# A change to a kernel

A Trainium2 kernel in raw Bass. Each change is traced through the code before it is run; then its result is given, and at the end why.

## The inputs

From the reference program:

~~~python
kernel_name = 'mk_lm_tower_d1_tok_ids512_r4_483175'
~~~

The reference program's inputs, by name, type and shape:

~~~text
x: int32 [2, 1024]
L0_tok_emb_table: float32 [125, 128]
L0_tok_conv_w: float32 [128, 4, 2]
L0_attn_Wq: float32 [512, 128]
L0_attn_Wk: float32 [512, 128]
L0_attn_Wv: float32 [512, 128]
L0_attn_Wo: float32 [128, 512]
L0_ffn_ln_g: float32 [128]
L0_ffn_ln_b: float32 [128]
L0_ffn_attn_w: float32 [128, 128]
L0_ffn_attn_b: float32 [128]
L0_ffn_gate_w: float32 [8, 128]
L0_ffn_fc1_w: float32 [8, 512, 128]
L0_ffn_fc1_b: float32 [8, 512]
L0_ffn_fc2_w: float32 [8, 128, 512]
L0_ffn_fc2_b: float32 [8, 128]
L0_ffn_next_w: float32 [128, 128]
L0_ffn_next_b: float32 [128]
~~~

## The kernel

This version passes the check below. Parts that the changes do not touch are left out, as marked.

~~~python
from contextlib import ExitStack
import concourse.bass as bass
from concourse import mybir
F32 = mybir.dt.float32
F32R = mybir.dt.float32r
BF16 = mybir.dt.bfloat16
I32 = mybir.dt.int32
ALU = mybir.AluOpType
ACT = mybir.ActivationFunctionType
AX = mybir.AxisListType
C = 128
B, S = 2, 1024
HEADS, D = 8, 64
PAIRS = HEADS // 2
STEPS = B * PAIRS
CHUNK = 128
NCH = B * S // CHUNK
KCH = S // CHUNK
GROUP = 4
NG = NCH // GROUP
E, HID = 8, 512
HC = HID // 128
TAPS = 2
EPS = 1e-5
SCALE = float(D) ** -0.5
BANK = 512
SLOTS = 3
POOL_ADDS = 4
MAXES = [("max", h, qc) for h in range(2) for qc in range(KCH)]
MAXES_IN = (0, 2, 3, 3, 2, 2, 2, 2)
assert sum(MAXES_IN) == len(MAXES)
PROLOGUE = ([(("q",), -2), (("k",), -2)] + [(item, -1) for item in MAXES]
            + [(("rows",), -1), (("q",), -1), (("k",), -1)])
def step_order(prepare):
    order = []
    for kc in range(KCH):
        at = sum(MAXES_IN[:kc])
        extra = MAXES[at:at + MAXES_IN[kc]] if prepare else []
        order += [("exp", kc, 0)] + extra[:1] + [("exp", kc, 1)] + extra[1:]
        if kc:
            order.append(("pv", kc - 1))
    if prepare:
        return order + [("q",), ("rows",), ("pv", KCH - 1), ("k",), ("den",)]
    return order + [("pv", KCH - 1), ("den",)]
ITEMS = len([i for i in step_order(True) if i[0] != "pv"])
assert ITEMS % SLOTS == 0
def numbered(prepare=True):
    n = 0
    for item in step_order(prepare):
        if item[0] == "pv":
            yield item, None
        else:
            yield item, n
            n += 1
def item_count(s, n):
    return s * ITEMS + (len(PROLOGUE) + n + 1)
def slot_of(n):
    return (len(PROLOGUE) + n) % SLOTS
def target(item, s):
    return s + {"q": 2, "k": 2, "max": 1, "rows": 1}.get(item[0], 0)
def parity(item, p):
    return 1 - p if item[0] in ("max", "rows") else p
def adds_before_reuse(kc):
    return kc - 1 if kc < 2 else max(kc - 2, 1)
def build(nc, x, emb, conv_w, wq, wk, wv, wo, ln_g, ln_b, attn_w, attn_b,
          fc1_w, fc1_b, fc2_w, fc2_b, next_w, next_b, out):
    VOCAB = emb.shape[0]
    with ExitStack() as ctx:
        def sem(name):
            return ctx.enter_context(nc.semaphore(name))
        def sb(name, shape, dt=F32, scope=ctx):
            return scope.enter_context(nc.sbuf_tensor(name, shape, dt))
        slots = [ctx.enter_context(nc.psum_tensor(f"slot{i}", [128, 2 * BANK], F32)) for i in range(SLOTS)]
        acc_o = ctx.enter_context(nc.psum_tensor("acc_o", [128, 2 * BANK], F32))
        def bank(k):
            t = slots[k // 2] if k < 2 * SLOTS else acc_o
            return t[:, (k % 2) * BANK:(k % 2 + 1) * BANK]
        ident = sb("ident", [128, 128])
        ones32 = sb("ones32", [128, 32])
        iota_i = sb("iota_i", [128, 1], I32)
        iota_f = sb("iota_f", [128, 1])
        eps = sb("eps", [128, 1])
        group_mask = sb("group_mask", [128, 32])
        chunk_mask = sb("chunk_mask", [KCH, KCH, CHUNK], BF16)
        woT = sb("woT", [128, PAIRS, C])
        small = sb("small", [128, 2 * C + 43])
        next_b_row = sb("next_b_row", [128, C])
        stats = sb("stats", [128, GROUP, 6])
        mv = sb("mv", [128, GROUP, 2])
        std = sb("std", [128, GROUP])
        rstd = sb("rstd", [128, GROUP])
        residual = sb("residual", [128, NCH, C])
        attn_out = sb("attn_out", [128, STEPS, S])
        v_all = sb("v_all", [128, STEPS, KCH, 2 * D])
        with ExitStack() as front:
# ... lines 96 to 104 left out
            raw_bias = sb("raw_bias", [43, C], F32, front)
        with ExitStack() as att:
            sums = [sb(f"sums{h}", [128, S], F32, att) for h in range(2)]
            den_sb = sb("den_sb", [128, BANK], F32, att)
            den_flat = sb("den_flat", [128, 2 * S // 128], F32, att)
            inv_flat = sb("inv_flat", [128, 2 * S // 128], F32, att)
            inv_sb = sb("inv_sb", [128, S], F32, att)
            o_sb = sb("o_sb", [128, S], F32, att)
            wqk = sb("wqk", [C, PAIRS, 2, 2 * D], F32, att)
            xR = sb("xR", [C, B * S], F32R, att)
            xL = sb("xL", [C, B * S], F32R, att)
            w_stR = sb("w_stR", [C, 2, 2 * D], F32R, att)
            w_stL = sb("w_stL", [C, 2, 2 * D], F32R, att)
            q_full = [[sb(f"q_full{p}{h}", [128, S], F32R, att) for h in range(2)] for p in range(2)]
            q_max = [[sb(f"q_max{p}{h}", [128, S], F32R, att) for h in range(2)] for p in range(2)]
            k_round = [[sb(f"k_round{p}{h}", [128, S], F32R, att) for h in range(2)] for p in range(2)]
            k_rest = [[sb(f"k_rest{p}{h}", [128, S], F32R, att) for h in range(2)] for p in range(2)]
            v_st = [sb(f"v_st{p}", [128, KCH, 2 * D], F32, att) for p in range(2)]
            probs = [[sb(f"probs{h}{i}", [128, S], F32, att) for i in range(2)] for h in range(2)]
            maxes = [sb(f"maxes{h}", [128, KCH], F32, att) for h in range(2)]
        fc1T = sb("fc1T", [128, E, HC, C])
        fc2T = sb("fc2T", [128, E, HC, C])
        normed2 = sb("normed2", [128, NCH, C])
        h1n = sb("h1n", [128, NCH, C])
        normT = [sb(f"normT{i}", [128, BANK]) for i in range(2)]
        xaT = sb("xaT", [C, B * S])
        hidT = [sb(f"hidT{i}", [128, HC, B * CHUNK]) for i in range(2)]
        yT = [sb(f"yT{i}", [C, B * CHUNK]) for i in range(2)]
        z_pre = [sb(f"z_pre{i}", [128, B, C]) for i in range(2)]
        z_act = [sb(f"z_act{i}", [128, B, C]) for i in range(2)]
# ... lines 135 to 138 left out
        PAD = 2 * NCH * C
# ... lines 140 to 144 left out
        FCN = E * HC * C
# ... lines 146 to 153 left out
        out_stored = [sem("out_stored_even"), sem("out_stored_odd")]
        zeroed, consts_made = sem("zeroed"), sem("consts_made")
        iota_cast, onehot_made, diag_made = sem("iota_cast"), sem("onehot_made"), sem("diag_made")
        turned, tables_sb, folded_ready, folded_sb = sem("turned"), sem("tables_sb"), sem("folded_ready"), sem("folded_sb")
        weights_sb, wv_rest, small_sb = sem("weights_sb"), sem("wv_rest"), sem("small_sb")
        conv_filled, h0_made, residual_made = sem("conv_filled"), sem("h0_made"), sem("residual_made")
        xt_filled, x_rounded, x_rest = sem("xt_filled"), sem("x_rounded"), sem("x_rest")
        v_filled, v_even_sb, v_odd_sb = sem("v_filled"), sem("v_even_sb"), sem("v_odd_sb")
        ln_stats, ln_aggr, ln_std, ln_rstd, ln_out = (sem(n) for n in ("ln_stats", "ln_aggr", "ln_std", "ln_rstd", "ln_out"))
        pads_made = sem("pads_made")
        filled = sem("filled")
        pv_done = sem("pv_done")
        exped = sem("exped")
        rounded = sem("rounded")
        doubled = sem("doubled")
        split = sem("split")
        maxed = sem("maxed")
        rows_made = sem("rows_made")
        summed = [sem("summed_a"), sem("summed_b")]
        den_copied = sem("den_copied")
        o_copied = sem("o_copied")
        den_spread = sem("den_spread")
        inverted = sem("inverted")
        inv_stored = sem("inv_stored")
        inv_loaded = sem("inv_loaded")
        normalised = sem("normalised")
        w_staged = sem("w_staged")
        v_staged = sem("v_staged")
# ... lines 182 to 186 left out
        def release(item, s):
            kind, v = item[0], target(item, s)
            if kind == "exp":
                return exped, s * 2 * KCH + (2 * item[1] + item[2] + 1)
            if kind in "qk":
                return split, v * 4 + (2 if kind == "q" else 4)
            if kind == "max":
                return maxed, v * 2 * KCH + (KCH * item[1] + item[2] + 1)
            if kind == "rows":
                return rows_made, v * 2 + 2
            return den_copied, s + 1
        inv_dram = nc.dram_tensor("inv_scratch", [128, 2 * S // 128], F32, kind="Internal").ap()
        out_d = out.rearrange("b (e p) c -> e p b c", p=CHUNK)
        block = ctx.enter_context(nc.Block())
        @block.sync
        def _(sp):
            for b in range(B):
                sp.dma_start(ids[:, b * S:(b + 1) * S], x[b:b + 1, :].partition_broadcast(VOCAB)
                             .rearrange("p a n -> p (a n)")).then_inc(ids_loaded, 16)
            sp.dma_start(raw_w[:, 2], wv.rearrange("(r p) c -> p r c", p=128)).then_inc(w_loaded, 16)
            sp.dma_start(raw_wo, wo.rearrange("c (r e) -> c r e", e=128)).then_inc(w_loaded, 16)
            sp.dma_start(raw_small[:, 0, :], attn_w).then_inc(small_loaded, 16)
            sp.dma_start(raw_small[:, 1, :], next_w).then_inc(small_loaded, 16)
            sp.dma_start(raw_bias[0:32, :], fc1_b.rearrange("e (r p) -> (e r) p", p=128)).then_inc(small_loaded, 16)
            sp.dma_start(raw_bias[32:40, :], fc2_b).then_inc(small_loaded, 16)
            for i, vec in enumerate((ln_g, ln_b, attn_b)):
                sp.dma_start(raw_bias[40 + i:41 + i, :], vec.rearrange("(a c) -> a c", a=1)).then_inc(small_loaded, 16)
            sp.dma_start(next_b_row[:, :], next_b.rearrange("(a c) -> a c", a=1).partition_broadcast(128)
                         .rearrange("p a c -> p (a c)")).then_inc(small_loaded, 16)
            def spread(s):
                sp.wait_ge(den_copied, s + 1)
                sp.dma_start(den_flat[:, :], den_sb[0:128:32, :]).then_inc(den_spread, 16)
                sp.wait_ge(inverted, s + 1)
                sp.dma_start(inv_dram[:, :], inv_flat[:, :]).then_inc(inv_stored, 16)
                sp.wait_ge(inv_stored, s * 16 + 16)
                for h in range(2):
                    sp.dma_start(inv_sb[h * D:(h + 1) * D, :],
                                 inv_dram[h * 64:(h + 1) * 64, :].rearrange("(a p) n -> a (p n)", a=1)
                                 .partition_broadcast(D).rearrange("p a n -> p (a n)")).then_inc(inv_loaded, 16)
            spread(0)
            with sp.Fori(1, STEPS - 2, 2) as it:
                spread(it)
                spread(it + 1)
            sp.wait_ge(v_staged, STEPS)
            for e in range(0, E, 2):
                sp.dma_start(raw_fc1[:, e:e + 2], fc1_w[e:e + 2].rearrange("e (r p) c -> p e r c", p=128)).then_inc(fc_loaded, 16)
                sp.dma_start(raw_fc2[:, e:e + 2], fc2_w[e:e + 2].rearrange("e d (r c) -> d e r c", c=C)).then_inc(fc_loaded, 16)
            spread(STEPS - 1)
            for e in range(E):
                sp.wait_ge(out_made, e + 1)
                sp.dma_start(out_d[e], out_sb[e % 2][:, :, :]).then_inc(out_stored[e % 2], 16)
            for stored in out_stored:
                sp.wait_ge(stored, 16 * E // 2)
        @block.tensor
        def _(pe):
# ... lines 242 to 256 left out
            pe.wait_ge(tables_sb, 2)
            pe.matmul(bank(7)[0:VOCAB, 0:TAPS * C], embT[:, :], convT[:, :], start=True, stop=True).then_inc(folded_ready, 1)
            pe.wait_ge(small_loaded, 16 * 8)
            for i in range(2):
# ... lines 261 to 277 left out
            for g in range(NG):
# ... lines 279 to 285 left out
                for j in range(GROUP):
                    last = pe.transpose(bank(2 + g % 2)[:, j * CHUNK:(j + 1) * CHUNK], x1[:, g * GROUP + j, :], ident[:, :])
                last.then_inc(xt_filled, 1)
                if g + 2 < NG:
                    conv(g + 2)
                pe.wait_ge(x_rest, g + 1)
                for j in range(GROUP):
                    t = g * GROUP + j
                    if t >= 4:
                        pe.wait_ge((v_even_sb, v_odd_sb)[t % 2], (t - 4) // 2 + 1)
                    rows = slice(t * CHUNK, (t + 1) * CHUNK)
                    for i, (xs, ws) in enumerate(((xR, wvR), (xL, wvR), (xR, wvL))):
                        last = pe.matmul(bank(4 + t % 4), xs[:, rows], ws[:, :], start=(i == 0), stop=(i == 2))
                    last.then_inc(v_filled, 1)
            def prep_item(item, slot, p, v, token0):
                kind = item[0]
                if kind in "qk":
                    if kind == "q":
                        pe.wait_ge(w_staged, v * 2 + 2)
                    w = "qk".index(kind)
                    for half in range(2):
                        cols = bass.ds(token0 + half * BANK, BANK)
                        for i, (ws, xs) in enumerate(((w_stR, xR), (w_stL, xR), (w_stR, xL))):
                            last = pe.matmul(slot[:, half * BANK:(half + 1) * BANK], ws[:, w, :], xs[:, cols],
                                             start=(i == 0), stop=(i == 2))
                elif kind == "max":
                    _, h, qc = item
                    if h == 0 and qc == 0:
                        pe.wait_ge(doubled, v * 4 + 2)
                        pe.wait_ge(split, v * 4 + 4)
                    for half in range(2):
                        cols = slice(half * BANK, (half + 1) * BANK)
                        last = pe.matmul(slot[:, cols], q_full[p][h][:, qc * CHUNK:(qc + 1) * CHUNK],
                                         k_round[p][h][:, cols], start=True, stop=True)
                else:
                    pe.wait_ge(maxed, v * 2 * KCH + 2 * KCH)
                    for h in range(2):
                        last = pe.transpose(slot[0:KCH, h * BANK:h * BANK + CHUNK], maxes[h][:, :], ident[:, :])
                last.then_inc(filled, 1)
            def pe_step(s, p, prepare, s_is_first=False):
                token0 = (((s + 2) // PAIRS) % B) * S if prepare else 0
                if s_is_first:
                    earlier = PROLOGUE
                else:
                    earlier = [(i, s - 1) for i, n in numbered(True) if n is not None]
                emptied = [release(i, es) for i, es in earlier[-SLOTS:]]
                for item, n in numbered(prepare):
                    if n is None:
                        kc = item[1]
                        pe.wait_ge(exped, s * 2 * KCH + (2 * kc + 2))
                        if kc == 0:
                            pe.wait_ge(v_staged, s + 1)
                            if not s_is_first:
                                pe.wait_ge(o_copied, s)
                        for half in range(2):
                            cols = slice(half * BANK, (half + 1) * BANK)
                            for h in range(2):
                                last = pe.matmul(acc_o[h * D:(h + 1) * D, cols], v_st[p][:, kc, h * D:(h + 1) * D],
                                                 probs[h][kc % 2][:, cols], start=(kc == 0), stop=(kc == KCH - 1))
                        last.then_inc(pv_done, 1)
                        continue
                    slot = slots[slot_of(n)]
                    pe.wait_ge(*emptied[n])
                    emptied.append(release(item, s))
                    if item[0] == "exp":
                        _, kc, h = item
                        if kc == 0:
                            pe.wait_ge(doubled, s * 4 + 4)
                            pe.wait_ge(rows_made, s * 2 + (h + 1))
                        keys = slice(kc * CHUNK, (kc + 1) * CHUNK)
                        for i, (ks, qs) in enumerate(((k_round, q_full), (k_rest, q_max))):
                            for half in range(2):
                                cols = slice(half * BANK, (half + 1) * BANK)
                                last = pe.matmul(slot[:, cols], ks[p][h][:, keys], qs[p][h][:, cols],
                                                 start=(i == 0), stop=(i == 1))
                        last.then_inc(filled, 1)
                    elif item[0] == "den":
                        for h in range(2):
                            pe.wait_ge(summed[h], (s + 1) * (KCH - 1))
                        for h in range(2):
                            for half in range(2):
                                quad = 32 * (2 * h + half)
                                last = pe.matmul(slot[quad:quad + 32, 0:BANK], ones32[:, :],
                                                 sums[h][:, half * BANK:(half + 1) * BANK], start=True, stop=True)
                        last.then_inc(filled, 1)
                    else:
                        prep_item(item, slot, parity(item, p), target(item, s), token0)
            pe.wait_ge(v_even_sb, NCH // 2)
            pe.wait_ge(v_odd_sb, NCH // 2)
            pe.wait_ge(pads_made, 1)
            emptied = []
            for n, (item, s) in enumerate(PROLOGUE):
                if n >= SLOTS:
                    pe.wait_ge(*emptied[n - SLOTS])
                emptied.append(release(item, s))
                prep_item(item, slots[n % SLOTS], target(item, s) % 2, target(item, s), 0)
            pe_step(0, 0, True, s_is_first=True)
            with pe.Fori(1, STEPS - 2, 2) as it:
# ... lines 384 to 386 left out
            def fct(k):
                if k >= 4:
                    pe.wait_ge((fct_even_sb, fct_odd_sb)[k % 2], (k - 4) // 2 + 1)
                pe.wait_ge(fc_loaded, 16 * 2 * E // 2)
                raw = raw_fc1 if k % 2 == 0 else raw_fc2
                for r in range(HC):
                    last = pe.transpose(bank(k % 4)[:, r * C:(r + 1) * C], raw[:, k // 2, r, :], ident[:, :])
                last.then_inc(fct_filled, 1)
# ... lines 395 to 426 left out
            def hidden(e):
                if e == 0:
                    pe.wait_ge(fct_even_sb, E)
                    pe.wait_ge(fct_odd_sb, E)
                    pe.wait_ge(xa_made, NG)
                if e >= SLOTS:
                    pe.wait_ge(hid_made, HC * (e - SLOTS + 1))
                toks = xaT[:, :].rearrange("c (b n) -> c b n", b=B)[:, :, e * CHUNK:(e + 1) * CHUNK]
                slot = slots[e % SLOTS][:, :].rearrange("p (r b n) -> p r b n", r=HC, b=B)
                for r in range(HC):
                    last = pe.matmul(slot[:, r], fc1T[:, e, r, :], toks, start=True, stop=True)
                last.then_inc(hid_filled, 1)
            def second(e):
                pe.wait_ge(hid_made, HC * (e + 1))
                if e >= 2:
                    pe.wait_ge(z_biased, e - 1)
                for r in range(HC):
                    last = pe.matmul(acc_o[:, (e % 2) * BANK:(e % 2) * BANK + B * CHUNK], fc2T[:, e, r, :],
                                     hidT[e % 2][:, r, :], start=(r == 0), stop=(r == HC - 1))
                last.then_inc(y_filled, 1)
            def third(e):
                pe.wait_ge(y_made, e + 1)
                for b in range(B):
                    o = (e % 2) * BANK + B * CHUNK + b * C
                    last = pe.matmul(acc_o[:, o:o + C], yT[e % 2][:, b * CHUNK:(b + 1) * CHUNK], next_wT,
                                     start=True, stop=True)
                last.then_inc(z_filled, 1)
# ... lines 454 to 461 left out
        def _(act):
# ... lines 463 to 466 left out
            for w in range(2):
                act.wait_ge(turned, 2 + w)
                src = bank(1 + w).rearrange("c (r n) -> c r n", n=128)
                act.copy(wqk[:, :, w, :], src).then_inc(weights_sb, 1)
            act.wait_ge(turned, 4)
            act.copy(wvR[:, :], bank(3)).then_inc(weights_sb, 2)
            act.wait_ge(turned, 5)
            act.copy(woT[:, :, :], bank(4).rearrange("p (r c) -> p r c", c=C)).then_inc(weights_sb, 2)
            def ln_sqrt(n):
                act.wait_ge(ln_aggr, GROUP * (n + 1))
                act.activation(std[:, :], mv[:, :, 1], ACT.Sqrt, bias=eps[:, 0:1]).then_inc(ln_std, 1)
            def relu(g):
                act.wait_ge(conv_filled, g + 1)
                act.activation(h0[:, g * GROUP:(g + 1) * GROUP, :],
                               bank(g % 2).rearrange("p (t c) -> p t c", c=C), ACT.Relu).then_inc(h0_made, 1)
# ... lines 482 to 484 left out
            for g in range(NG):
                ln_sqrt(g)
                act.wait_ge(xt_filled, g + 1)
                act.copy(xR[:, g * BANK:(g + 1) * BANK], bank(2 + g % 2)).then_inc(x_rounded, 1)
                if g + 2 < NG:
                    relu(g + 2)
                for j in range(0, GROUP, 2):
                    b, kc = divmod(g * GROUP + j, KCH)
                    act.wait_ge(v_filled, g * GROUP + j + 1)
                    act.copy(v_all[:, b * PAIRS:(b + 1) * PAIRS, kc, :],
                             bank(4 + j).rearrange("p (r d) -> p r d", r=PAIRS)).then_inc(v_even_sb, 1)
            def act_item(item, count, slot, p, s, first):
                kind = item[0]
                if kind == "exp":
                    _, kc, h = item
                    act.wait_ge(filled, count)
                    if not (first and kc < 2):
                        act.wait_ge(pv_done, s * KCH + (kc - 1))
                        act.wait_ge(summed[h], s * (KCH - 1) + adds_before_reuse(kc))
                    act.activation(probs[h][kc % 2][:, :], slot[:, :], ACT.Exp, scale=SCALE).then_inc(exped, 1)
                elif kind in "qk":
                    act.wait_ge(filled, count)
                    for h in range(2):
                        act.copy((q_full if kind == "q" else k_round)[p][h][0:D, :],
                                 slot[h * D:(h + 1) * D, :]).then_inc(rounded, 1)
                elif kind == "den":
                    act.wait_ge(pv_done, s * KCH + KCH)
                    if not first:
                        act.wait_ge(normalised, s)
                    act.copy(o_sb[:, :], acc_o[:, :]).then_inc(o_copied, 1)
                    act.wait_ge(filled, count)
                    act.copy(den_sb[:, :], slot[:, 0:BANK]).then_inc(den_copied, 1)
            def second_copies(kind, p, v):
                act.wait_ge(rounded, v * 4 + (2 if kind == "q" else 4))
                for h in range(2):
                    if kind == "q":
                        act.copy(q_max[p][h][0:D, :], q_full[p][h][0:D, :].bitcast(F32)).then_inc(doubled, 1)
                    else:
                        act.copy(k_round[p][h][D:128, :], k_round[p][h][0:D, :].bitcast(F32)).then_inc(doubled, 1)
            def act_step(s, p, prepare, first=False):
                for item, n in numbered(prepare):
                    if prepare and item == ("exp", 1, 0):
                        second_copies("k", 1 - p, s + 1)
                    if prepare and item == ("pv", 3):
                        second_copies("q", 1 - p, s + 1)
                    if n is not None:
                        act_item(item, item_count(s, n), slots[slot_of(n)], parity(item, p), s, first)
            act.wait_ge(pads_made, 1)
            for n, (item, s) in enumerate(PROLOGUE):
                act_item(item, n + 1, slots[n % SLOTS], target(item, s) % 2, s, True)
                if n == 1:
                    second_copies("k", 0, 0)
                    second_copies("q", 0, 0)
            act_step(0, 0, True, first=True)
            with act.Fori(1, STEPS - 2, 2) as it:
                act_step(it, 1, True)
                act_step(it + 1, 0, True)
            act_step(STEPS - 1, 1, False)
            def fct_copy(k):
                act.wait_ge(fct_filled, k + 1)
                if k == 0:
                    act.wait_ge(normalised, STEPS)
                act.copy(fc1T[:, k // 2, :, :], bank(k % 4).rearrange("p (r c) -> p r c", c=C)).then_inc(fct_even_sb, 1)
            def norm_t(g):
                act.wait_ge(nt_filled, g + 1)
                if g >= 2:
                    act.wait_ge(xa_filled, g - 1)
                act.activation(normT[g % 2][:, :], bank(4 + g), ACT.Identity, bias=b_col, scale=g_col).then_inc(normT_made, 1)
            def xa_copy(g):
                act.wait_ge(xa_filled, g + 1)
                act.activation(xaT[:, g * BANK:(g + 1) * BANK], bank(4 + g), ACT.Identity, bias=attn_b_col).then_inc(xa_made, 1)
            act.wait_ge(o_copied, STEPS)
            for what, i in (("ln", 0), ("fct", 0), ("fct", 2), ("ln", 1), ("fct", 4), ("fct", 6), ("nt", 0),
# ... lines 558 to 583 left out
        def _(dve):
# ... lines 585 to 588 left out
            for t in range(TAPS):
                dve.tensor_tensor(conv_diag[:, t, :].rearrange("o (g i) -> o g i", i=4),
                                  conv_sb[:, :, t].unsqueeze(1).broadcast_to([C, 32, 4]),
                                  group_mask[:, :].unsqueeze(2).broadcast_to([C, 32, 4]), ALU.mult).then_inc(diag_made, 1)
            dve.wait_ge(iota_cast, 1)
            dve.wait_ge(ids_loaded, 16 * B)
# ... lines 595 to 606 left out
            def layernorm(n, src, dst):
# ... lines 608 to 617 left out
                for j in range(GROUP):
                    dve.tensor_scalar(dst[:, j, :], src[:, j, :], mv[:, j, 0:1], rstd[:, j:j + 1],
                                      ALU.subtract, ALU.mult).then_inc(ln_out, 1)
            for g in range(NG):
                own = slice(g * GROUP, (g + 1) * GROUP)
                dve.wait_ge(h0_made, g + 1)
                layernorm(g, h0[:, own, :], x1[:, own, :])
                dve.wait_ge(x_rounded, g + 1)
                dve.tensor_tensor(xL[:, g * BANK:(g + 1) * BANK], bank(2 + g % 2),
                                  xR[:, g * BANK:(g + 1) * BANK].bitcast(F32), ALU.subtract).then_inc(x_rest, 1)
                for j in range(1, GROUP, 2):
                    b, kc = divmod(g * GROUP + j, KCH)
                    dve.wait_ge(v_filled, g * GROUP + j + 1)
                    dve.tensor_copy(v_all[:, b * PAIRS:(b + 1) * PAIRS, kc, :],
                                    bank(4 + j).rearrange("p (r d) -> p r d", r=PAIRS)).then_inc(v_odd_sb, 1)
            def stage_w(v):
                src = wqk[:, v % PAIRS, :, :]
                dve.tensor_copy(w_stR[:, :, :], src).then_inc(w_staged, 1)
                dve.wait_ge(w_staged, v * 2 + 1)
                dve.tensor_tensor(w_stL[:, :, :], src, w_stR[:, :, :].bitcast(F32), ALU.subtract).then_inc(w_staged, 1)
            def dve_item(item, count, slot, p, s):
                kind = item[0]
                if kind == "exp":
                    _, kc, h = item
                    if h == 1 and kc >= POOL_ADDS:
                        dve.wait_ge(exped, s * 2 * KCH + (2 * kc + 1))
                        dve.wait_ge(summed[0], s * (KCH - 1) + (kc - 1))
                        dve.tensor_tensor(sums[0][:, :], sums[0][:, :], probs[0][kc % 2][:, :], ALU.add).then_inc(summed[0], 1)
                elif kind in "qk":
                    whole = q_full if kind == "q" else k_round
                    for h in range(2):
                        rest = q_full[p][h][D:128, :] if kind == "q" else k_rest[p][h][0:D, :]
                        dve.wait_ge(rounded, target(item, s) * 4 + (h + (1 if kind == "q" else 3)))
                        dve.tensor_tensor(rest, slot[h * D:(h + 1) * D, :], whole[p][h][0:D, :].bitcast(F32),
                                          ALU.subtract).then_inc(split, 1)
                elif kind == "max":
                    _, h, qc = item
                    dve.wait_ge(filled, count)
                    dve.reduce_max(maxes[h][:, qc:qc + 1], slot[:, :], AX.X).then_inc(maxed, 1)
                elif kind == "rows":
                    dve.wait_ge(filled, count)
                    for h in range(2):
                        dve.tensor_tensor(q_max[p][h][D:D + KCH, :].rearrange("c (a n) -> c a n", a=KCH),
                                          slot[0:KCH, h * BANK:h * BANK + CHUNK].unsqueeze(1)
                                          .broadcast_to([KCH, KCH, CHUNK]),
                                          chunk_mask[:, :, :], ALU.mult).then_inc(rows_made, 1)
            def invert(s):
                dve.wait_ge(den_spread, s * 16 + 16)
                dve.reciprocal(inv_flat[:, :], den_flat[:, :]).then_inc(inverted, 1)
            def stage_v(v, p):
                dve.tensor_copy(v_st[p][:, :, :], v_all[:, v, :, :]).then_inc(v_staged, 1)
            def dve_step(s, p, prepare, first=False):
                for item, n in numbered(prepare):
                    if item == ("pv", 0):
                        if not first:
                            invert(s - 1)
                        if prepare:
                            if not first:
                                dve.wait_ge(pv_done, s * KCH)
                            stage_v(s + 1, 1 - p)
                    if n is not None:
                        dve_item(item, item_count(s, n), slots[slot_of(n)], parity(item, p), s)
                    if item == ("max", 0, 2):
                        stage_w(s + 2)
            dve.wait_ge(pads_made, 1)
            dve.wait_ge(v_even_sb, NCH // 2)
            dve.wait_ge(v_odd_sb, NCH // 2)
            stage_v(0, 0)
            stage_w(0)
            for n, (item, s) in enumerate(PROLOGUE):
                dve_item(item, n + 1, slots[n % SLOTS], target(item, s) % 2, s)
                if item == ("max", 0, 2):
                    stage_w(1)
            dve_step(0, 0, True, first=True)
            with dve.Fori(1, STEPS - 2, 2) as it:
                dve_step(it, 1, True)
                dve_step(it + 1, 0, True)
            dve_step(STEPS - 1, 1, False)
            invert(STEPS - 1)
            def fct_copy(k):
                dve.wait_ge(fct_filled, k + 1)
                if k == 1:
                    dve.wait_ge(normalised, STEPS)
                dve.tensor_copy(fc2T[:, k // 2, :, :], bank(k % 4).rearrange("p (r c) -> p r c", c=C)).then_inc(fct_odd_sb, 1)
# ... lines 702 to 712 left out
            for e in range(E + 1):
                if e < E:
                    dve.wait_ge(y_filled, e + 1)
                    dve.tensor_scalar(yT[e % 2][:, :], acc_o[:, (e % 2) * BANK:(e % 2) * BANK + B * CHUNK],
                                      fc2_b_col[:, e:e + 1], None, ALU.add).then_inc(y_made, 1)
                if e >= 1:
                    i = (e - 1) % 2
                    dve.wait_ge(z_filled, e)
                    if e >= 3:
                        dve.wait_ge(z_made, e - 2)
                    dve.tensor_tensor(z_pre[i][:, :, :],
                                      acc_o[:, i * BANK + B * CHUNK:(i + 1) * BANK].rearrange("p (b c) -> p b c", b=B),
                                      next_b_row[:, :].unsqueeze(1).broadcast_to([128, B, C]), ALU.add).then_inc(z_biased, 1)
        @block.gpsimd
        def _(pool):
            pool.memset(ident[:, :], 0.0).then_inc(zeroed, 1)
            pool.memset(chunk_mask[:, :, :], 0.0).then_inc(zeroed, 1)
            pool.memset(group_mask[:, :], 1.0).then_inc(zeroed, 1)
            pool.memset(ones32[:, :], 1.0)
            pool.memset(eps[:, :], EPS)
            pool.iota(iota_i[:, :], pattern=[[0, 1]], base=0, channel_multiplier=1)
            pool.wait_ge(zeroed, 3)
            pool.affine_select(out=group_mask[:, :], in_=group_mask[:, :], compare_op=ALU.is_ge, fill=0.0, base=0,
                               pattern=[[-4, 32]], channel_multiplier=1).then_inc(zeroed, 1)
            pool.wait_ge(zeroed, 4)
            pool.affine_select(out=group_mask[:, :], in_=group_mask[:, :], compare_op=ALU.is_ge, fill=0.0, base=3,
                               pattern=[[4, 32]], channel_multiplier=-1)
            pool.affine_select(out=ident[:, :], in_=ident[:, :], compare_op=ALU.not_equal, fill=1.0, base=0,
                               pattern=[[-1, 128]], channel_multiplier=1).then_inc(consts_made, 1)
            pool.affine_select(out=chunk_mask[:, :, :], in_=chunk_mask[:, :, :], compare_op=ALU.not_equal, fill=-1.0, base=0,
                               pattern=[[-1, KCH], [0, CHUNK]], channel_multiplier=1)
            for p in range(2):
                for h in range(2):
                    pool.memset(q_max[p][h][:, :].bitcast(F32), 0.0)
                    last = pool.memset(k_rest[p][h][:, :].bitcast(F32), 1.0)
            last.then_inc(pads_made, 1)
            for g in range(NG):
                own = slice(g * GROUP, (g + 1) * GROUP)
                pool.wait_ge(ln_out, GROUP * (g + 1))
                pool.wait_ge(onehot_made, B + 1)
                pool.tensor_tensor(residual[:, own, :], h0[:, own, :], x1[:, own, :], ALU.add).then_inc(residual_made, 1)
            def normalise(s):
                pool.wait_ge(inv_loaded, s * 32 + 32)
                pool.tensor_tensor(attn_out[:, s, :], o_sb[:, :], inv_sb[:, :], ALU.mult).then_inc(normalised, 1)
            def pool_step(s, p, prepare, first=False):
                for kc in range(1, KCH):
                    if kc == 6 and not first:
                        normalise(s - 1)
                    for h in range(2):
                        if h == 0 and kc >= POOL_ADDS:
                            continue
                        pool.wait_ge(exped, s * 2 * KCH + (2 * kc + h + 1))
                        if kc == 1 and not first:
                            pool.wait_ge(den_copied, s)
                        if kc > 1:
                            pool.wait_ge(summed[h], s * (KCH - 1) + (kc - 1))
                        before = probs[h][0] if kc == 1 else sums[h]
                        pool.tensor_tensor(sums[h][:, :], before[:, :], probs[h][kc % 2][:, :], ALU.add).then_inc(summed[h], 1)
            pool_step(0, 0, True, first=True)
            with pool.Fori(1, STEPS - 2, 2) as it:
                pool_step(it, 1, True)
                pool_step(it + 1, 0, True)
            pool_step(STEPS - 1, 1, False)
            normalise(STEPS - 1)
            h1 = residual[:, :, :].rearrange("p (b e) c -> p b e c", b=B)
            for e in range(E):
                pool.wait_ge(z_made, e + 1)
                if e >= 2:
                    pool.wait_ge(out_stored[e % 2], 16 * (e // 2))
                pool.tensor_tensor(out_sb[e % 2][:, :, :], z_act[e % 2][:, :, :], h1[:, :, e, :], ALU.add).then_inc(out_made, 1)
_INS = ["x", "L0_tok_emb_table", "L0_tok_conv_w", "L0_attn_Wq", "L0_attn_Wk", "L0_attn_Wv", "L0_attn_Wo",
        "L0_ffn_ln_g", "L0_ffn_ln_b", "L0_ffn_attn_w", "L0_ffn_attn_b", "L0_ffn_fc1_w", "L0_ffn_fc1_b",
        "L0_ffn_fc2_w", "L0_ffn_fc2_b", "L0_ffn_next_w", "L0_ffn_next_b"]
_OUT = ((2, 1024, 128), "float32")
def kernel(**inputs):
# ... lines 788 to 792 left out
    for name in _INS:
        a = np.ascontiguousarray(inputs[name])
        arrays[f"in_{name}"] = a
        args.append(nc.dram_tensor(f"in_{name}", a.shape, mybir.dt.from_np(a.dtype), kind="ExternalInput").ap())
    args.append(nc.dram_tensor("out_h", _OUT[0], mybir.dt.from_np(np.dtype(_OUT[1])), kind="ExternalOutput").ap())
# ... lines 798 to 801 left out
~~~

## The check

Each version is built for the chip and then run in the instruction-level simulator with its race detector on. The run must end, and the outputs must be finite and agree with the reference within bounds. A version can fail by a data race, a semaphore race, a deadlock, NaN or inf, wrong values, a read of memory that it has not written, or a refusal by the build. The simulator fills memory that was never written with NaN and refuses most reads of bytes that still belong to an earlier tile.

## Change 1, to the kernel above

~~~diff
--- before.py
+++ after.py
@@ -3,7 +3,6 @@
 from concourse import mybir
 F32 = mybir.dt.float32
 F32R = mybir.dt.float32r
-BF16 = mybir.dt.bfloat16
 I32 = mybir.dt.int32
 ALU = mybir.AluOpType
 ACT = mybir.ActivationFunctionType
@@ -81,7 +80,6 @@
         iota_f = sb("iota_f", [128, 1])
         eps = sb("eps", [128, 1])
         group_mask = sb("group_mask", [128, 32])
-        chunk_mask = sb("chunk_mask", [KCH, KCH, CHUNK], BF16)
         woT = sb("woT", [128, PAIRS, C])
         small = sb("small", [128, 2 * C + 43])
         next_b_row = sb("next_b_row", [128, C])
@@ -122,6 +120,7 @@
             v_st = [sb(f"v_st{p}", [128, KCH, 2 * D], F32, att) for p in range(2)]
             probs = [[sb(f"probs{h}{i}", [128, S], F32, att) for i in range(2)] for h in range(2)]
             maxes = [sb(f"maxes{h}", [128, KCH], F32, att) for h in range(2)]
+            neg_max = sb("neg_max", [KCH, 2, CHUNK], F32R, att)
         fc1T = sb("fc1T", [128, E, HC, C])
         fc2T = sb("fc2T", [128, E, HC, C])
         normed2 = sb("normed2", [128, NCH, C])
@@ -165,10 +164,12 @@
         pv_done = sem("pv_done")
         exped = sem("exped")
         rounded = sem("rounded")
-        doubled = sem("doubled")
+        k_doubled = sem("k_doubled")
+        q_doubled = [sem("q_doubled_even"), sem("q_doubled_odd")]
         split = sem("split")
         maxed = sem("maxed")
         rows_made = sem("rows_made")
+        rows_loaded = sem("rows_loaded")
         summed = [sem("summed_a"), sem("summed_b")]
         den_copied = sem("den_copied")
         o_copied = sem("o_copied")
@@ -193,7 +194,7 @@
             if kind == "max":
                 return maxed, v * 2 * KCH + (KCH * item[1] + item[2] + 1)
             if kind == "rows":
-                return rows_made, v * 2 + 2
+                return rows_made, v + 1
             return den_copied, s + 1
         inv_dram = nc.dram_tensor("inv_scratch", [128, 2 * S // 128], F32, kind="Internal").ap()
         out_d = out.rearrange("b (e p) c -> e p b c", p=CHUNK)
@@ -223,10 +224,29 @@
                     sp.dma_start(inv_sb[h * D:(h + 1) * D, :],
                                  inv_dram[h * 64:(h + 1) * 64, :].rearrange("(a p) n -> a (p n)", a=1)
                                  .partition_broadcast(D).rearrange("p a n -> p (a n)")).then_inc(inv_loaded, 16)
-            spread(0)
+            def double(p, v):
+                sp.wait_ge(rounded, v * 4 + 4)
+                for h in range(2):
+                    sp.dma_start(k_round[p][h][D:128, :].bitcast(F32), k_round[p][h][0:D, :].bitcast(F32)).then_inc(k_doubled, 16)
+                for h in range(2):
+                    sp.dma_start(q_max[p][h][0:D, :].bitcast(F32), q_full[p][h][0:D, :].bitcast(F32)).then_inc(q_doubled[p], 16)
+            def max_rows(p, v):
+                sp.wait_ge(rows_made, v + 1)
+                for h in range(2):
+                    sp.dma_start(q_max[p][h][D:D + 1, :].bitcast(F32).rearrange("a (c n) -> a c n", c=KCH),
+                                 neg_max[:, h, :].bitcast(F32)).then_inc(rows_loaded, 16)
+            def sp_step(s, p):
+                max_rows(1 - p, s + 1)
+                double(p, s + 2)
+                spread(s)
+            sp.wait_ge(pads_made, 1)
+            double(0, 0)
+            max_rows(0, 0)
+            double(1, 1)
+            sp_step(0, 0)
             with sp.Fori(1, STEPS - 2, 2) as it:
-                spread(it)
-                spread(it + 1)
+                sp_step(it, 1)
+                sp_step(it + 1, 0)
             sp.wait_ge(v_staged, STEPS)
             for e in range(0, E, 2):
                 sp.dma_start(raw_fc1[:, e:e + 2], fc1_w[e:e + 2].rearrange("e (r p) c -> p e r c", p=128)).then_inc(fc_loaded, 16)
@@ -311,7 +331,7 @@
                 elif kind == "max":
                     _, h, qc = item
                     if h == 0 and qc == 0:
-                        pe.wait_ge(doubled, v * 4 + 2)
+                        pe.wait_ge(k_doubled, v * 32 + 32)
                         pe.wait_ge(split, v * 4 + 4)
                     for half in range(2):
                         cols = slice(half * BANK, (half + 1) * BANK)
@@ -350,8 +370,8 @@
                     if item[0] == "exp":
                         _, kc, h = item
                         if kc == 0:
-                            pe.wait_ge(doubled, s * 4 + 4)
-                            pe.wait_ge(rows_made, s * 2 + (h + 1))
+                            pe.wait_ge(q_doubled[p], (s - p) * 16 + 32)
+                            pe.wait_ge(rows_loaded, s * 32 + 32)
                         keys = slice(kc * CHUNK, (kc + 1) * CHUNK)
                         for i, (ks, qs) in enumerate(((k_round, q_full), (k_rest, q_max))):
                             for half in range(2):
@@ -514,27 +534,13 @@
                     act.copy(o_sb[:, :], acc_o[:, :]).then_inc(o_copied, 1)
                     act.wait_ge(filled, count)
                     act.copy(den_sb[:, :], slot[:, 0:BANK]).then_inc(den_copied, 1)
-            def second_copies(kind, p, v):
-                act.wait_ge(rounded, v * 4 + (2 if kind == "q" else 4))
-                for h in range(2):
-                    if kind == "q":
-                        act.copy(q_max[p][h][0:D, :], q_full[p][h][0:D, :].bitcast(F32)).then_inc(doubled, 1)
-                    else:
-                        act.copy(k_round[p][h][D:128, :], k_round[p][h][0:D, :].bitcast(F32)).then_inc(doubled, 1)
             def act_step(s, p, prepare, first=False):
                 for item, n in numbered(prepare):
-                    if prepare and item == ("exp", 1, 0):
-                        second_copies("k", 1 - p, s + 1)
-                    if prepare and item == ("pv", 3):
-                        second_copies("q", 1 - p, s + 1)
                     if n is not None:
                         act_item(item, item_count(s, n), slots[slot_of(n)], parity(item, p), s, first)
             act.wait_ge(pads_made, 1)
             for n, (item, s) in enumerate(PROLOGUE):
                 act_item(item, n + 1, slots[n % SLOTS], target(item, s) % 2, s, True)
-                if n == 1:
-                    second_copies("k", 0, 0)
-                    second_copies("q", 0, 0)
             act_step(0, 0, True, first=True)
             with act.Fori(1, STEPS - 2, 2) as it:
                 act_step(it, 1, True)
@@ -635,7 +641,7 @@
                 dve.tensor_copy(w_stR[:, :, :], src).then_inc(w_staged, 1)
                 dve.wait_ge(w_staged, v * 2 + 1)
                 dve.tensor_tensor(w_stL[:, :, :], src, w_stR[:, :, :].bitcast(F32), ALU.subtract).then_inc(w_staged, 1)
-            def dve_item(item, count, slot, p, s):
+            def dve_item(item, count, slot, p, s, first=False):
                 kind = item[0]
                 if kind == "exp":
                     _, kc, h = item
@@ -656,18 +662,21 @@
                     dve.reduce_max(maxes[h][:, qc:qc + 1], slot[:, :], AX.X).then_inc(maxed, 1)
                 elif kind == "rows":
                     dve.wait_ge(filled, count)
-                    for h in range(2):
-                        dve.tensor_tensor(q_max[p][h][D:D + KCH, :].rearrange("c (a n) -> c a n", a=KCH),
-                                          slot[0:KCH, h * BANK:h * BANK + CHUNK].unsqueeze(1)
-                                          .broadcast_to([KCH, KCH, CHUNK]),
-                                          chunk_mask[:, :, :], ALU.mult).then_inc(rows_made, 1)
+                    if not first:
+                        dve.wait_ge(rows_loaded, target(item, s) * 32)
+                    dve.tensor_scalar(neg_max[:, :, :], slot[0:KCH, :].rearrange("c (h n) -> c h n", h=2)[:, :, 0:CHUNK],
+                                      -1.0, None, ALU.mult).then_inc(rows_made, 1)
             def invert(s):
                 dve.wait_ge(den_spread, s * 16 + 16)
                 dve.reciprocal(inv_flat[:, :], den_flat[:, :]).then_inc(inverted, 1)
             def stage_v(v, p):
                 dve.tensor_copy(v_st[p][:, :, :], v_all[:, v, :, :]).then_inc(v_staged, 1)
             def dve_step(s, p, prepare, first=False):
-                for item, n in numbered(prepare):
+                items = list(numbered(prepare))
+                if prepare:
+                    q, rows = (next(i for i, (item, _) in enumerate(items) if item == (kind,)) for kind in ("q", "rows"))
+                    items[q], items[rows] = items[rows], items[q]
+                for item, n in items:
                     if item == ("pv", 0):
                         if not first:
                             invert(s - 1)
@@ -685,7 +694,7 @@
             stage_v(0, 0)
             stage_w(0)
             for n, (item, s) in enumerate(PROLOGUE):
-                dve_item(item, n + 1, slots[n % SLOTS], target(item, s) % 2, s)
+                dve_item(item, n + 1, slots[n % SLOTS], target(item, s) % 2, s, True)
                 if item == ("max", 0, 2):
                     stage_w(1)
             dve_step(0, 0, True, first=True)
@@ -726,21 +735,18 @@
         @block.gpsimd
         def _(pool):
             pool.memset(ident[:, :], 0.0).then_inc(zeroed, 1)
-            pool.memset(chunk_mask[:, :, :], 0.0).then_inc(zeroed, 1)
             pool.memset(group_mask[:, :], 1.0).then_inc(zeroed, 1)
             pool.memset(ones32[:, :], 1.0)
             pool.memset(eps[:, :], EPS)
             pool.iota(iota_i[:, :], pattern=[[0, 1]], base=0, channel_multiplier=1)
-            pool.wait_ge(zeroed, 3)
+            pool.wait_ge(zeroed, 2)
             pool.affine_select(out=group_mask[:, :], in_=group_mask[:, :], compare_op=ALU.is_ge, fill=0.0, base=0,
                                pattern=[[-4, 32]], channel_multiplier=1).then_inc(zeroed, 1)
-            pool.wait_ge(zeroed, 4)
+            pool.wait_ge(zeroed, 3)
             pool.affine_select(out=group_mask[:, :], in_=group_mask[:, :], compare_op=ALU.is_ge, fill=0.0, base=3,
                                pattern=[[4, 32]], channel_multiplier=-1)
             pool.affine_select(out=ident[:, :], in_=ident[:, :], compare_op=ALU.not_equal, fill=1.0, base=0,
                                pattern=[[-1, 128]], channel_multiplier=1).then_inc(consts_made, 1)
-            pool.affine_select(out=chunk_mask[:, :, :], in_=chunk_mask[:, :, :], compare_op=ALU.not_equal, fill=-1.0, base=0,
-                               pattern=[[-1, KCH], [0, CHUNK]], channel_multiplier=1)
             for p in range(2):
                 for h in range(2):
                     pool.memset(q_max[p][h][:, :].bitcast(F32), 0.0)
~~~

### Trace

1. Hunks in order.
- Names: BF16 and `chunk_mask` (2048 B) go; `neg_max` [8,2,128] F32R (1024 B) joins `att`.
- Semaphores: `doubled` becomes `k_doubled` and `q_doubled[2]`; `rows_loaded` is new; the rows release becomes `rows_made, v + 1`.
- SP gets `double`, `max_rows`, `sp_step`.
- PE: the max item waits on `k_doubled`, exp kc 0 on `q_doubled[p]` and `rows_loaded`.
- ACT loses `second_copies`.
- DVE: rows is one `tensor_scalar` into `neg_max`; q and rows are swapped in `dve_step`; `first` is added.
- Pool: the `chunk_mask` work goes; `zeroed` waits become 2 and 3.

2. Space. Permanent: 780 (ident, ones32, iotas, eps, group_mask) + 2048 + 1196 + 512 + 160 + 8192 + 32768 + 32768 = 78424 B. `att`: sums to inv_sb 14464, o_sb 4096, wqk 4096, xR/xL 16384, w_st 2048, q_full, q_max, k_round, k_rest 65536, v_st 8192, probs 16384, maxes 64, neg_max 1024 = 132288. Total 210712, below about 212,800, and 1024 less than before. It fits.

3. Is the single maximum row the right arithmetic? `k_rest` rows 64 to 127 are 1.0 and `q_max` is zeroed there. Row 64 receives neg_max[c,h,n] at column c*128+n, so each query gets -max once. Before, eight masked rows summed to the same. The values hold.

4. Operands. `slot[0:KCH, :]` viewed [8,2,512] and cut to [8,2,128] reads PSUM into SBUF on DVE, one PSUM input: legal. The row DMA has 8×128 elements on both sides, the destination's partition dim being size 1, so no later dim steps partitions. Shapes differ in form only, as for `den_flat` from `den_sb[0:128:32]`. Both sides are bitcast to F32, so there is no cast on HWDGE. The copied bits were already rounded by ACT or DVE.

5. Pool constants. Two counted memsets give `zeroed` 2, the first select 3, then the wait for 3. The second select is ordered after the first. Closed.

6. Can other increments meet the `k_doubled` wait? Two DMAs per v give v*32+32. double(v+1) needs `rounded` (v+1)*4+4, from k(v+1), which PE issues after max(v), where it waited for v*32+32. For v=0 the prologue has the maxes before the second q and k; for s=3 the maxes for 4 precede k for 5. Closed.

7. `q_doubled[p]`: s=0 waits 32, s=2 waits 64, s=1 waits 32, s=7 waits 6*16+32 = 128, the fourth pair of parity 1 (v=1,3,5,7). double(s+2) follows k(s+2), which follows exp(s, 0) on PE. Parity 1's early double(1,1) has its own semaphore. Closed.

8. `rows_loaded`: exp in step s waits 32(s+1); rows for s+1 is produced later. DVE waits target*32 before rewriting `neg_max`, which covers the preceding row DMAs: step 0 waits 32, step 6 waits 224. The prologue has no earlier reader. Closed.

9. Does the DVE swap deadlock? The tail on PE is max6, exp71, max7, q, rows, k, den. Rows needs exp71's slot, k needs max7's, den needs q's `split`. PE can fill rows without q being released, so DVE may take rows first. The tuples keep their n, so counts are right, and q still precedes k in `split`. Closed.

10. Does SP block? sp_step(0) does max_rows(1,1), double(0,2) and spread(0). Spread waits `inverted` 1, given at pv 0 of step 1. Step 1's first exps need rows_loaded 64 and its maxes k_doubled 96, both issued before spread(0). Step 6 needs `rounded` 8*4+4 = 36: the prologue gives 8 and steps 0 to 6 give 28, so 36 is reached. No hang.

11. Overwrites inside the loop. double(p, s+2) writes `k_round[p][64:]` and `q_max[p][0:64]` after k(s+2) filled, hence after all exps of s, since matmuls complete in program order. ACT's next write of `q_full[p]` and `k_round[p]` follows PE's waits on those DMAs. `max_rows` writes only row 64. SP waits `pads_made` before its first write. Closed while each double has a consumer.

12. Which doubles have none? sp_step(6, 0) calls double(0, 8). Its `k_doubled` value 288 would be waited for by maxes for v=8, but step 7 has prepare=False and no maxes. Its `q_doubled[0]` value 160 would be waited for by exp of step 8, absent. ACT's old copies ran only to v=7, as engine instructions. The increments of v=8 are met by no wait on any engine. Omitted lines cannot wait on `k_doubled`, a name introduced only in these hunks.

13. What lies over these bytes afterwards? Counted from the `att` start: q_full[0] 41088–49280, q_max[0] 57472–65664, k_round[0] 73856–82048. `att` closes before `fc1T` is allocated: fc1T/fc2T 0–32768, normed2 to 40960, h1n to 49152, normT to 53248, xaT to 61440, hidT[0] to 65536, yT and z_pre to 73728, z_act to 75776. So the DMA into q_max[0] partitions 0–63 meets `xaT` and `hidT`, the DMA into k_round[0] partitions 64–127 meets `z_act`, and the read of q_full[0] meets `h1n`.

14. Does something else order them? ACT writes `xaT` after `xa_filled`, reached through `normalised` and `o_copied`. The DMA's predecessors (`rounded` 36) are in that chain, but its completion is not. SP issued spread(6) and spread(7) afterwards and those are awaited. The Trainium skill (DMA page) says completion is not FIFO per issuing engine and that the author's ordering is the completion semaphore. A strongly ordered semaphore write covers earlier writes on its own SDMA engine, which could drain these writes physically after a 16-engine `inv_loaded` DMA, but that is no wait on these DMAs, and it does not cover a checker that tracks each completion. The same-queue out stores use even and odd semaphores, which fits treating completions as unordered.

15. `neg_max` is the last tensor of `att`, at 131264–132288 from its start, past the end of the `front` layout, so it covers none of its bytes.

16. Weighing: the loop protocol closes, arithmetic and space hold. The surplus double(0, 8) is certain on every schedule: DMA writes with no awaited completion, followed by ACT writes to the same bytes. In time it would normally finish a step earlier, so values would likely stay right; the forecast is a data race report. The remaining doubt is whether later DMAs on the queue count as ordering.

Verdict before the run: it fails with a data race (chance of passing: 30 in 100).

### Result

The version passed the check.

## Why change 1 passed

A near version was refused by the build:

~~~text
ValueError: only gpsimd can initiate dmas that cast (dtypes that differ, or float32r to float32r), but attempted to cast in_=AP(tensor=SBTensorHandle(name='k_round00', shape=VecI64([128, 1024]), dtype=dt.float32r, base_partition=0, manual_sbuf_range=None, manual_base_name=None, donated_from=None), offset=0, ap=[[1024, 64], [1, 1024]], const_val=None, runtime_checks=(), dep_tracking_offset=None) to out=AP(tensor=SBTensorHandle(name='k_round00', shape=VecI64([128, 1024]), dtype=dt.float32r, base_partition=0, manual_sbuf_range=None, manual_base_name=None, donated_from=None), offset=65536, ap=[[1024, 64], [1, 1024]], const_val=None, runtime_checks=(), dep_tracking_offset=None)
[cut]
~~~

From that version to this one:

~~~diff
--- before.py
+++ after.py
@@ -166,5 +166,5 @@
         rounded = sem("rounded")
         k_doubled = sem("k_doubled")
-        q_doubled = sem("q_doubled")
+        q_doubled = [sem("q_doubled_even"), sem("q_doubled_odd")]
         split = sem("split")
         maxed = sem("maxed")
@@ -228,12 +228,12 @@
                 sp.wait_ge(rounded, v * 4 + 4)
                 for h in range(2):
-                    sp.dma_start(k_round[p][h][D:128, :], k_round[p][h][0:D, :]).then_inc(k_doubled, 16)
+                    sp.dma_start(k_round[p][h][D:128, :].bitcast(F32), k_round[p][h][0:D, :].bitcast(F32)).then_inc(k_doubled, 16)
                 for h in range(2):
-                    sp.dma_start(q_max[p][h][0:D, :], q_full[p][h][0:D, :]).then_inc(q_doubled, 16)
+                    sp.dma_start(q_max[p][h][0:D, :].bitcast(F32), q_full[p][h][0:D, :].bitcast(F32)).then_inc(q_doubled[p], 16)
             def max_rows(p, v):
                 sp.wait_ge(rows_made, v + 1)
                 for h in range(2):
-                    sp.dma_start(q_max[p][h][D:D + 1, :].rearrange("a (c n) -> a c n", c=KCH),
-                                 neg_max[:, h, :]).then_inc(rows_loaded, 16)
+                    sp.dma_start(q_max[p][h][D:D + 1, :].bitcast(F32).rearrange("a (c n) -> a c n", c=KCH),
+                                 neg_max[:, h, :].bitcast(F32)).then_inc(rows_loaded, 16)
             def sp_step(s, p):
                 max_rows(1 - p, s + 1)
@@ -371,5 +371,5 @@
                         _, kc, h = item
                         if kc == 0:
-                            pe.wait_ge(q_doubled, s * 32 + 32)
+                            pe.wait_ge(q_doubled[p], (s - p) * 16 + 32)
                             pe.wait_ge(rows_loaded, s * 32 + 32)
                         keys = slice(kc * CHUNK, (kc + 1) * CHUNK)
~~~

Besides the cast that the build refused, a break was possible at the first wait of a step on the DMA copies of q. SP issues `double(1, 1)` after `double(0, 0)` with no wait on the completion of the first one's q copies; only its k copies are awaited, by PE before the maxes that `max_rows(0, 0)` depends on. With the near version's single `q_doubled`, the step 0 wait for 32 could be filled partly by increments of `double(1, 1)`. The DMA skill page warns of this for DMAs in flight that share a semaphore. `q_doubled[p]` with `(s - p) * 16 + 32` closes it: 32 for s=0, 64 for s=2, 128 for s=7. `double(p, s+2)` needs the k item that PE issues after it has passed step s's wait. That mixing was not run, because the build refused first.

The message names `k_round00` copied float32r to float32r, and its rule is that only gpsimd may start such a DMA. The DMA skill page agrees: a float32r destination always casts. The `.bitcast(F32)` on both sides makes it a plain copy; the bits were already rounded by ACT.

The surplus `double(0, 8)` is followed on SP by `spread(6)`, whose `inv_loaded` DMAs are awaited by Pool. By that page, 64 partitions on both sides give 16 engines, and each increment lands after that engine's earlier writes. This likely explains the silence; the run does not show how the checker orders them.

On a chip. No chip run of this version is shown, and a pass in the simulator leaves that open.

The trace in hindsight. The forecast was wrong. Steps 14 and 16 went wrong. Step 14 stated the mechanism, a strongly ordered semaphore write on the same SDMA engine, then set it aside: "that is no wait on these DMAs". It assumed, without support, a checker that demands an awaited semaphore for each DMA, and took the even and odd out stores as evidence. That split only keeps two stores in flight from filling one count.

The printed code gives the chain: `double(p, s + 2)` stands before `spread(s)`; `pool.wait_ge(inv_loaded, s * 32 + 32)` precedes `normalised`; ACT waits `normalised` before its last `o_sb` copy and again in its `fct_copy`. The double's and the `inv_loaded` DMAs' 64-partition sides spread over the same 16 engines, so the full count covers the earlier writes. "Completion is not FIFO" is the page's case of a later DMA on fewer engines.

The surplus DMA of step 12 and the overlap of step 13 recount correctly, and the passing version has both. Steps 4 and 7 had the real risks closed.

To carry over. When copies move from a compute engine to an SP queue, give DMAs that can be in flight together separate semaphores where a wait for some of them could be filled partly by increments of the others, and bitcast float32r on both sides. Before calling an unawaited DMA a race, check whether a later awaited DMA on the same row uses every SDMA engine that it used.
